# A change to a kernel

A Trainium2 kernel in raw Bass. Each change is traced through the code before it is run; then its result is given, and at the end why.

## The kernel

This version passes the check below. Parts that the changes do not touch are left out, as marked.

~~~python
from contextlib import ExitStack
import concourse.bass as bass
from concourse import mybir
F32 = mybir.dt.float32
BF16 = mybir.dt.bfloat16
ALU = mybir.AluOpType
ACT = mybir.ActivationFunctionType
AX_X = mybir.AxisListType.X
P = 128
HEADS = 16
DH = 64
HG = 4
GROUPS = HEADS // HG
SLOTS = 2 * GROUPS
QK_SCALE = 8.0
EPS = 1e-5
NORM_FLOOR_SQ = 1e-24
MASKED = -3.0e38
C_IDENT, C_SHIFT, C_BAND, C_ROTA, C_ROTB, C_CAUSAL, C_CUMSUM, C_ROWS, C_PICK, C_END = (
    0, 128, 256, 384, 512, 640, 768, 896, 900, 1924)
MH = 8
MD = 32
M_EPS = 1e-6
def live(index, total):
    return not isinstance(index, int) or 0 <= index < total
def due(count):
    return not isinstance(count, int) or count > 0
def program(nc, x, ctxt, gate_w, gate_b, mln_scale, consts, wqk, wv, q_scale, k_scale, wo, ln_g, ln_b, w1, b1, w2, b2, F, out):
    NB, S, D = x.shape
    L = wqk.shape[0]
    NPAIR = NB // 2
    NT = L * NPAIR
    TS = SLOTS * NT
    KC = D // P
    INNER = HEADS * DH
    GF = HG * DH
    OC = INNER // P
    FC = (F + P - 1) // P
    FREM = F - (FC - 1) * P
    fsize = [P] * (FC - 1) + [FREM]
    TOK = 2 * P
    with ExitStack() as ctx:
        def sb(name, shape, dt=F32):
            return ctx.enter_context(nc.sbuf_tensor(name, shape, dt))
        def ps(name):
            return ctx.enter_context(nc.psum_tensor(name, [P, 512], F32))
        def sem(name):
            return ctx.enter_context(nc.semaphore(name))
        pack = sb("pack", [P, C_END])
        ident = pack[:, C_IDENT:C_IDENT + P]
        shift = pack[:, C_SHIFT:C_SHIFT + P]
        rotA = pack[:, C_ROTA:C_ROTA + 2 * DH].rearrange("p (a d) -> p a d", a=2)
        rotB = pack[:, C_ROTB:C_ROTB + 2 * DH].rearrange("p (a d) -> p a d", a=2)
        ident_bf = sb("ident_bf", [P, P], BF16)
        band_bf = sb("band_bf", [P, 2, P], BF16)
        neghalf = sb("neghalf", [P, 8])
        qk_gain = sb("qk_gain", [P, L, 2, DH])
        lng_col = sb("lng_col", [P, L, KC])
        lnb_col = sb("lnb_col", [P, L, KC])
        b1_col = sb("b1_col", [P, L, 2, FC])
        b2_row = sb("b2_row", [P, L, D])
        Wqk = sb("Wqk", [P, GROUPS, KC, 2 * GF])
        Wv = sb("Wv", [P, GROUPS, KC, GF])
        Wo = sb("Wo", [P, OC, D])
        W1 = sb("W1", [P, FC, KC, 2, P])
        W2 = sb("W2", [P, FC, D])
        y = sb("y", [P, NB, D])
        x1 = sb("x1", [P, NB, D])
# ... lines 69 to 77 left out
        m_ve = sb("m_ve", [P, 1])
        m_rstd = sb("m_rstd", [P, 1])
        qln = [sb(f"qln{i}", [P, D]) for i in range(2)]
        cst = [sb(f"cst{i}", [P, D]) for i in range(2)]
        V33 = [sb(f"V33_{i}", [P, MH, MD + 1]) for i in range(2)]
# ... lines 83 to 89 left out
        csum = sb("csum", [P, MH])
        gg = sb("gg", [P, MH])
        gT = sb("gT", [MH, P])
        gmax = sb("gmax", [P, MH])
        mlog = sb("mlog", [P, MH])
        dm = sb("dm", [P, MH, P])
        Dm = sb("Dm", [P, MH, P])
        en = [sb(f"en{i}", [P, MH]) for i in range(2)]
        Cm = [sb(f"Cm{i}", [P, MH, P]) for i in range(2)]
        CT = sb("CT", [P, MH, P])
# ... lines 100 to 124 left out
        u2 = sb("u2", [P, 2 * GF])
        u = [sb(f"urot{i}", [P, 2 * GF]) for i in range(2)]
        qkT = [sb(f"qkT{i}", [P, 4, P]) for i in range(2)]
        mx = sb("mx", [P, HG])
        sc = [sb(f"sc{i}", [P, HG, P]) for i in range(2)]
        pr = [sb(f"pr{i}", [P, HG, P]) for i in range(2)]
        PTs = [sb(f"PTs{i}", [P, HG, P]) for i in range(2)]
        V65 = [sb(f"V65_{i}", [P, HG, DH + 1]) for i in range(4)]
        rec = sb("rec", [P, HG])
        O = [sb(f"O{i}", [P, GF]) for i in range(2)]
# ... lines 135 to 142 left out
        zT = sb("zT", [P, KC, TOK])
        gel = [sb(f"gel{i}", [P, TOK]) for i in range(2)]
        hT = sb("hT", [P, FC, TOK])
        ffo = sb("ffo", [P, D])
        bQK, bV, bPVO, bPT, bTR, bY = [ps(n) for n in ("bQK", "bV", "bPVO", "bPT", "bTR", "bY")]
        bSIM = ctx.enter_context(nc.psum_tensor("bSIM", [P, 2, 512], F32))
        sims = bSIM[:, :, 0:2 * P].rearrange("p r (i j) -> p r i j", i=2)
        const_in = sem("const_in")
        pool_const = sem("pool_const")
        dve_const = sem("dve_const")
        wqkv_in = [sem(f"wqkv_in{g}") for g in range(GROUPS)]
        wo_in = sem("wo_in")
        w1_in = [sem(f"w1_in{c}") for c in range(FC)]
# ... lines 156 to 163 left out
        gelu_ready, xts_ready, sh_ready, z_ready = [sem(n) for n in ("gelu_ready", "xts_ready", "sh_ready", "z_ready")]
        ssr_ready, ss_ready, qn_ready, u1_ready, mx_ready, sub_ready, rec_ready, on_ready = [
            sem(n) for n in ("ssr_ready", "ss_ready", "qn_ready", "u1_ready", "mx_ready", "sub_ready", "rec_ready", "on_ready")]
# ... lines 167 to 170 left out
        mq_bst, mq_mv, mq_ve, mq_rstd, mq_ready, mc_ready, mT_done, mT_ready, qm_ready = [
            sem(n) for n in ("mq_bst", "mq_mv", "mq_ve", "mq_rstd", "mq_ready", "mc_ready", "mT_done", "mT_ready", "qm_ready")]
        mg_done, gts_ready, nf_ready, ef_ready, lf_ready, logf_ready = [
            sem(n) for n in ("mg_done", "gts_ready", "nf_ready", "ef_ready", "lf_ready", "logf_ready")]
        cs_done, cs_ready, gg_ready, gT_done, gT_ready, mqk_done, gb_done, gmax_ready, dm_ready, mlog_ready = [
            sem(n) for n in ("cs_done", "cs_ready", "gg_ready", "gT_done", "gT_ready", "mqk_done", "gb_done", "gmax_ready",
                             "dm_ready", "mlog_ready")]
        Dm_ready, en_ready, Cm_ready, CT_done, CT_ready, v33_ready, mpv_done = [
            sem(n) for n in ("Dm_ready", "en_ready", "Cm_ready", "CT_done", "CT_ready", "v33_ready", "mpv_done")]
        nrm_ready, nrm2_ready, nrec_ready, hm_ready, mh_bst, mh_mv, mh_ve, mh_rstd, hn_ready, hs_ready = [
            sem(n) for n in ("nrm_ready", "nrm2_ready", "nrec_ready", "hm_ready", "mh_bst", "mh_mv", "mh_ve", "mh_rstd",
                             "hn_ready", "hs_ready")]
        nneg_ready = sem("nneg_ready")
        x1_ready, mf_bst, mf_mv, mf_ve, mf_rstd, res_ready = [
            sem(n) for n in ("x1_ready", "mf_bst", "mf_mv", "mf_ve", "mf_rstd", "res_ready")]
        block = ctx.enter_context(nc.Block())
        def m_sweep(eng, step):
            for b in range(4):
                step(b, b % 2)
            with eng.Fori(4, NB - 2, 2) as b:
                step(b, 0)
                step(b + 1, 1)
            for b in range(NB - 2, NB + 2):
                step(b, b % 2)
        def sweep(eng, body):
            body(0)
            body(1)
            with eng.Fori(2, NT) as n:
                body(n)
            body(NT)
            body(NT + 1)
        @block.sync
        def _(sp):
# ... lines 204 to 219 left out
            def load_layer(l):
                last = SLOTS * NPAIR * l - GROUPS
                for g in range(GROUPS):
                    if due(last + g + 1):
                        sp.wait_ge(v_done, last + g + 1)
                    sp.dma_start(Wqk[:, g], wqk[l, g]).then_inc(wqkv_in[g], 16)
                    sp.dma_start(Wv[:, g], wv[l, g]).then_inc(wqkv_in[g], 16)
                if due(NB * l):
                    sp.wait_ge(wo_done, NB * l)
                sp.dma_start(Wo[:], wo[l]).then_inc(wo_in, 16)
                for c in range(FC):
                    if due(FC * NPAIR * l - FC + c + 1):
                        sp.wait_ge(w1_done, FC * NPAIR * l - FC + c + 1)
                    sp.dma_start(W1[:, c], w1[l, c]).then_inc(w1_in[c], 16)
                if due(NB * l):
                    sp.wait_ge(w2_done, NB * l)
                sp.dma_start(W2[:], w2[l]).then_inc(w2_in, 16)
            load_layer(0)
            with sp.Fori(1, L) as l:
                load_layer(l)
            for i in range(4):
                sp.wait_ge(res_ready, i + 1)
                q = slice(i * NB // 4, (i + 1) * NB // 4)
                sp.dma_start(out[q].rearrange("b s d -> s b d"), y[:, q, :]).then_inc(out_done, 16)
            sp.wait_ge(out_done, 64)
        n_const = 8 + 3 * L + 3
        @block.tensor
        def _(pe):
            mm = nc.tensor.matmul
            def transpose_y(G, par, s):
                pe.wait_ge(ycur_ready, G + 1)
                if due(s - 2):
                    pe.wait_ge(pts_ready, s - 2)
                for c in range(KC):
                    last = nc.tensor.transpose(bPT[:, c * P:(c + 1) * P], ycur[par][:, c * P:(c + 1) * P], ident)
                last.then_inc(xt_done, 1)
            def body(n):
                layer = n // NPAIR
                for k in range(SLOTS):
# ... lines 259 to 285 left out
                    if k in (3, 7):
                        G = 2 * n + (1 if k == 3 else 2)
# ... lines 288 to 298 left out
                    if k == 6 and live(n - 1, NT):
                        if due(n):
                            pe.wait_ge(xn_ready, n)
                        if due(s - 2 if live(s - 3, TS) else 0):
                            pe.wait_ge(pts_ready, s - 2 if live(s - 3, TS) else 0)
                        for c in range(KC):
                            for b in range(2):
# ... lines 306 to 309 left out
                    if live(i, TS):
                        pe.wait_ge(qkt_ready, i + 1)
                        if due(i):
                            pe.wait_ge(sub_ready, i)
                        for r in range(2):
                            mm(bSIM[:, r, 0:2 * P], ident_bf[:], band_bf[:].rearrange("p h j -> p (h j)"), start=True,
                               stop=False, skip_group_check=True)
                        for h in range(HG):
                            r0 = DH * (h % 2)
                            last = mm(bSIM[:, h % 2, (h // 2) * P:(h // 2 + 1) * P], qkT[k % 2][r0:r0 + DH, h // 2, :],
                                      qkT[k % 2][r0:r0 + DH, 2 + h // 2, :], start=False, stop=h >= HG - 2,
                                      skip_group_check=True)
                        last.then_inc(sim_done, 1)
                    i = s - 3
                    if live(i, TS):
# ... lines 325 to 332 left out
                    G = 2 * n - 1 if k == 3 else 2 * n
# ... lines 334 to 341 left out
                    G = 2 * (n - 2) + (k - 4)
                    if k in (4, 5) and live(G, 2 * NT):
# ... lines 344 to 351 left out
                        else:
                            if due(NB + G):
                                pe.wait_ge(y_ready, NB + G)
                        for c in range(FC):
                            last = mm(bV[:, 0:D], hT[0:fsize[c], c, (k - 4) * P:(k - 3) * P], W2[0:fsize[c], c, :],
# ... lines 357 to 359 left out
                    if k not in (4, 5) and live(m, NT):
                        idx = FC * m + c1
                        if c1 == 0:
                            pe.wait_ge(z_ready, m + 1)
                        pe.wait_ge(w1_in[c1], 16 * (m // NPAIR + 1))
                        if due(idx):
                            pe.wait_ge(h_ready, idx)
                        for a in range(2):
                            for c in range(KC):
                                last = mm(bY[0:fsize[c1], a * TOK:(a + 1) * TOK], W1[:, c1, c, a, 0:fsize[c1]], zT[:, c, :],
                                          start=c == 0, stop=c == KC - 1)
                        last.then_inc(w1_done, 1)
                    i = s - 3
# ... lines 373 to 378 left out
                    if live(i, TS):
# ... lines 380 to 382 left out
                        if k in (3, 7):
                            G = 2 * n + (1 if k == 3 else 2)
# ... lines 385 to 403 left out
            def m_step(b, par):
                i = b - 1
                if live(i, NB):
                    pe.wait_ge(logf_ready, i + 1)
                    mm(bY[:, 0:MH], cumsum, logf[1 - par][:], start=True, stop=True).then_inc(cs_done, 1)
                if live(b, NB):
                    pe.wait_ge(mq_ready, b + 1)
                    pe.wait_ge(mc_ready, b + 1)
                    if live(b - 3, NB):
                        if due(b - 2):
# ... lines 414 to 417 left out
                        for c in range(KC):
                            last = nc.tensor.transpose(bQK[:, (a * KC + c) * P:(a * KC + c + 1) * P], src[:, c * P:(c + 1) * P], ident)
                    last.then_inc(mT_done, 1)
                i = b - 2
                if live(i, NB):
                    pe.wait_ge(Cm_ready, i + 1)
                    if due(i):
                        pe.wait_ge(CT_ready, i)
                    for h in range(MH):
                        bank = bPT if h < 4 else bTR
                        last = nc.tensor.transpose(bank[:, (h % 4) * P:(h % 4 + 1) * P], Cm[par][:, h, :], ident)
                    last.then_inc(CT_done, 1)
                i = b - 1
                if live(i, NB):
                    pe.wait_ge(gg_ready, i + 1)
                    if due(i):
                        pe.wait_ge(gT_ready, i)
                    nc.tensor.transpose(bPVO[0:MH, 0:P], gg[:], ident).then_inc(gT_done, 1)
                if live(b, NB):
                    pe.wait_ge(mT_ready, b + 1)
# ... lines 438 to 440 left out
                        src = qcT[par][:, c if c < 2 * KC else c - KC, :]
                        last = mm(bV[:, 0:2 * MH], src, Wg[:, c, :], start=c == 0, stop=c == 3 * KC - 1)
                    last.then_inc(mg_done, 1)
                i = b - 2
                if live(i, NB):
                    pe.wait_ge(CT_ready, i + 1)
                    pe.wait_ge(v33_ready, i + 1)
                    if due(b + 1 if live(b, NB) else 0):
                        pe.wait_ge(qm_ready, b + 1 if live(b, NB) else 0)
                    if due(i):
                        pe.wait_ge(hm_ready, i)
                    for h in range(MH):
                        last = mm(bQK[:, h * (MD + 1):(h + 1) * (MD + 1)], CT[:, h, :], V33[par][:, h, :], start=True, stop=True)
                    last.then_inc(mpv_done, 1)
                i = b - 1
                if live(i, NB):
                    if due(i if live(i - 1, NB) else 0):
                        pe.wait_ge(CT_ready, i if live(i - 1, NB) else 0)
                    pe.wait_ge(qm_ready, i + 1)
                    for h in range(MH):
# ... lines 461 to 481 left out
        def _(act):
            fn = nc.scalar.activation
            def evacuate_xT(G, par):
                act.wait_ge(xt_done, G + 1)
                if due(4 * (G - 1)):
                    act.wait_ge(v_done, 4 * (G - 1))
                fn(xT[par][:, 0, :], bPT[:, 0:P], ACT.Copy)
                fn(xT[par][:, 1, 1:P], bPT[:, P:2 * P - 1], ACT.Copy).then_inc(xts_ready, 1)
            def body(n):
                for k in range(SLOTS):
# ... lines 492 to 501 left out
                    if k in (3, 7):
                        G = 2 * n + (1 if k == 3 else 2)
# ... lines 504 to 522 left out
                    if live(i, TS):
                        act.wait_ge(sub_ready, i + 1)
                        if due(i - 1):
                            act.wait_ge(pt_done, i - 1)
                        fn(pr[k % 2][:], sc[k % 2][:], ACT.Exp).then_inc(exp_ready, 1)
                    m, c1 = (n - 1, k - 6) if k >= 6 else (n - 2, k + 2)
                    if k not in (4, 5) and live(m, NT):
# ... lines 530 to 532 left out
                        act.wait_ge(w1_done, idx + 1)
                        if due(idx - 1):
                            act.wait_ge(h_ready, idx - 1)
                        fn(gel[c1 % 2][0:f, :], bY[0:f, TOK:2 * TOK], ACT.Gelu, bias=b1_col[0:f, lm, 1, c1:c1 + 1]).then_inc(gelu_ready, 1)
                    i = s - 3
                    if live(i, TS):
                        act.wait_ge(ot_done, i + 1)
# ... lines 540 to 545 left out
                        g = (k + 1) % 4
                        fn(OTs[:, 2 * g:2 * g + 2, :].rearrange("p c t -> p (c t)"), bPVO[:, 0:GF], ACT.Copy).then_inc(ots_ready, 1)
                    i = s - 2
                    if live(i, TS):
                        act.wait_ge(pt_done, i + 1)
                        if due(i - 1):
                            act.wait_ge(pv_done, i - 1)
                        fn(PTs[k % 2][:].rearrange("p h t -> p (h t)"), bPT[:], ACT.Copy).then_inc(pts_ready, 1)
                    i = s - 1
                    if live(i, TS):
                        act.wait_ge(tr_done, i + 1)
                        if due(i - 1):
                            act.wait_ge(sim_done, i - 1)
                        fn(qkT[(k + 1) % 2][:].rearrange("p c t -> p (c t)"), bTR[:], ACT.Copy).then_inc(qkt_ready, 1)
            def m_step(b, par):
                if live(b, NB):
                    act.wait_ge(mT_done, b + 1)
                    if due(b - 1):
                        act.wait_ge(mqk_done, b - 1)
                    fn(qcT[par][:].rearrange("p c t -> p (c t)"), bQK[:], ACT.Copy).then_inc(mT_ready, 1)
                i = b - 2
                if live(i, NB):
                    act.wait_ge(CT_done, i + 1)
                    if due(i):
                        act.wait_ge(mpv_done, i)
                    fn(CT[:, 0:4].rearrange("p h t -> p (h t)"), bPT[:], ACT.Copy)
                    fn(CT[:, 4:8].rearrange("p h t -> p (h t)"), bTR[:], ACT.Copy).then_inc(CT_ready, 1)
                i = b - 1
                if live(i, NB):
                    act.wait_ge(gT_done, i + 1)
                    if due(i):
                        act.wait_ge(gb_done, i)
                    fn(gT[:], bPVO[0:MH, 0:P], ACT.Copy).then_inc(gT_ready, 1)
                if live(b, NB):
                    act.wait_ge(nf_ready, b + 1)
                    if due(b):
                        act.wait_ge(lf_ready, b)
                    fn(ef[:], nf[:], ACT.Exp).then_inc(ef_ready, 1)
                    act.wait_ge(ef_ready, b + 1)
                    if due(b):
                        act.wait_ge(logf_ready, b)
                    fn(lf[:], ef[:], ACT.Ln, bias=1.0).then_inc(lf_ready, 1)
                    act.wait_ge(mc_ready, b + 1)
                    if due(b - 1):
                        act.wait_ge(mpv_done, b - 1)
                    fn(V33[par][:, :, 0:MD], cst[par][:].rearrange("p (h d) -> p h d", h=MH), ACT.Copy).then_inc(v33_ready, 1)
                i = b - 1
                if live(i, NB):
                    act.wait_ge(dm_ready, i + 1)
                    if due(i):
                        act.wait_ge(Cm_ready, i)
                    fn(Dm[:], dm[:], ACT.Exp).then_inc(Dm_ready, 1)
                    act.wait_ge(mlog_ready, i + 1)
                    if due(i - 1):
                        act.wait_ge(nrm_ready, i - 1)
                    fn(en[1 - par][:], mlog[:], ACT.Exp, scale=-1.0).then_inc(en_ready, 1)
            act.wait_ge(dve_const, 3)
            m_sweep(act, m_step)
            evacuate_xT(0, 0)
            sweep(act, body)
        @block.vector
        def _(dve):
            V = nc.vector
            def residual(G):
                dve.wait_ge(wo_done, G + 1)
                dve.wait_ge(y_ready, G + 1)
                b = G % NB
                V.tensor_tensor(y[:, b, :], y[:, b, :], bV[:, 0:D], ALU.add).then_inc(y1_ready, 1)
            def final_add(G):
                b, lm = G % NB, G // NB
                dve.wait_ge(w2_done, G + 1)
                V.tensor_tensor(ffo[:], bV[:, 0:D], b2_row[:, lm, :], ALU.add).then_inc(ffo_ready, 1)
                dve.wait_ge(ffo_ready, G + 1)
                V.tensor_tensor(y[:, b, :], y[:, b, :], ffo[:], ALU.add).then_inc(y_ready, 1)
            def body(n):
                for k in range(SLOTS):
# ... lines 622 to 642 left out
                    if live(i, TS):
                        dve.wait_ge(sim_done, i + 1)
                        if due(i):
                            dve.wait_ge(sub_ready, i)
                        V.tensor_reduce(mx[:].rearrange("p (r i) -> p r i", r=2), sims, axis=AX_X, op=ALU.max).then_inc(mx_ready, 1)
                        dve.wait_ge(mx_ready, i + 1)
                        if due(i - 1):
                            dve.wait_ge(exp_ready, i - 1)
                        V.tensor_tensor(sc[k % 2][:].rearrange("p (r i) j -> p r i j", r=2), sims,
                                        mx[:].rearrange("p (r i) -> p r i", r=2).unsqueeze(3).broadcast_to([P, 2, 2, P]), ALU.subtract).then_inc(sub_ready, 1)
                    i = s - 3
                    if live(i, TS):
                        pv = bPVO[:, 0:HG * 65].rearrange("p (h d) -> p h d", h=HG)
                        dve.wait_ge(pv_done, i + 1)
                        if due(i):
                            dve.wait_ge(on_ready, i)
                        V.reciprocal(rec[:].unsqueeze(2), pv[:, :, DH:DH + 1]).then_inc(rec_ready, 1)
                        dve.wait_ge(rec_ready, i + 1)
                        if due(i - 1):
                            dve.wait_ge(ot_done, i - 1)
                        V.tensor_tensor(O[(k + 1) % 2][:].rearrange("p (h d) -> p h d", h=HG), pv[:, :, 0:DH],
                                        rec[:].unsqueeze(2).broadcast_to([P, HG, DH]), ALU.mult).then_inc(on_ready, 1)
                    if live(s, TS):
                        dve.wait_ge(rq_ready, s + 1)
# ... lines 667 to 702 left out
                    G = 2 * (n - 2) + (k - 4)
# ... lines 704 to 706 left out
                    if k not in (4, 5) and live(m, NT):
                        idx = FC * m + c1
                        lm = m // NPAIR
                        f = fsize[c1]
                        dve.wait_ge(gelu_ready, idx + 1)
                        if c1 == 0:
                            if due(2 * m):
                                dve.wait_ge(w2_done, 2 * m)
                        V.scalar_tensor_tensor(hT[0:f, c1, :], bY[0:f, 0:TOK], b1_col[0:f, lm, 0, c1:c1 + 1], gel[c1 % 2][0:f, :],
                                               op0=ALU.add, op1=ALU.mult).then_inc(h_ready, 1)
            dve.wait_ge(const_in, 16 * n_const)
            V.tensor_copy(ident_bf[:], ident)
            V.tensor_copy(band_bf[:], pack[:, C_BAND:C_BAND + P].unsqueeze(1).broadcast_to([P, 2, P])).then_inc(dve_const, 1)
            for i in range(2):
                V.memset(xT[i][:, 1, 0:1], 0.0)
            for i in range(4):
                last = V.memset(V65[i][:, :, DH:DH + 1], 1.0)
            last.then_inc(dve_const, 1)
            V.tensor_copy(causal_bf[:], pack[:, C_CAUSAL:C_CAUSAL + P].unsqueeze(1).broadcast_to([P, 4, P]))
            for i in range(2):
                V.memset(V33[i][:, :, MD:MD + 1], 1.0)
            V.memset(neghalf[:], -0.5).then_inc(dve_const, 1)
            def statistics(src, bst_, mv_, ve_, s_bst, s_mv, s_ve, count, freed):
                if due(freed[1]):
                    dve.wait_ge(freed[0], freed[1])
                V.memset(wait_carrier[:], 0.0)
                V.bn_stats(bst_[:], src).then_inc(s_bst, 1)
                dve.wait_ge(s_bst, count)
                V.memset(wait_carrier[:], 0.0)
                V.bn_aggr(mv_[:], bst_[:]).then_inc(s_mv, 1)
                dve.wait_ge(s_mv, count)
                V.tensor_scalar_add(ve_[:], mv_[:, 1:2], EPS).then_inc(s_ve, 1)
            def query_statistics(b):
                statistics(x1[:, b, :], m_bst, m_mv, m_ve, mq_bst, mq_mv, mq_ve, b + 1, (mq_ready, b))
            def query(b, par):
                dve.wait_ge(mq_rstd, b + 1)
                if due(b - 1):
                    dve.wait_ge(mT_done, b - 1)
                V.tensor_scalar(qln[par][:], x1[:, b, :], m_mv[:, 0:1], m_rstd[:, 0:1], ALU.subtract, ALU.mult).then_inc(mq_ready, 1)
            def m_step(b, par):
                i = b - 1
                if live(i, NB):
# ... lines 749 to 751 left out
                    if due(i):
                        dve.wait_ge(gT_done, i)
                    V.tensor_tensor(gg[:], gts[1 - par][:, 0:MH], bY[:, 0:MH], ALU.subtract).then_inc(gg_ready, 1)
                    V.tensor_copy(csum[:], bY[:, 0:MH]).then_inc(cs_ready, 1)
                if live(b, NB):
                    dve.wait_ge(mT_ready, b + 1)
                    if due(b - 1):
                        dve.wait_ge(mqk_done, b - 1)
                    for c in range(KC):
                        last = V.tensor_tensor(qm[par][:, 4 * c:4 * c + 4, :], bQK[:, c * P:(c + 1) * P].unsqueeze(1).broadcast_to([P, 4, P]),
# ... lines 762 to 764 left out
                    if due(b - 1):
                        dve.wait_ge(gg_ready, b - 1)
                    V.tensor_tensor(gts[par][:], bV[:, 0:2 * MH], gbias[:], ALU.add).then_inc(gts_ready, 1)
                    fg = gts[par][:, MH:2 * MH]
                    dve.wait_ge(gts_ready, b + 1)
# ... lines 770 to 777 left out
                if live(i, NB):
# ... lines 779 to 792 left out
                    if due(i):
                        dve.wait_ge(hn_ready, i)
                    V.tensor_tensor(hm[:].rearrange("p (h d) -> p h d", h=MH), hv[:, :, 0:MD],
                                    nrec[:].unsqueeze(2).broadcast_to([P, MH, MD]), ALU.mult).then_inc(hm_ready, 1)
                    dve.wait_ge(hm_ready, i + 1)
                    statistics(hm[:], h_bst, h_mv, h_ve, mh_bst, mh_mv, mh_ve, i + 1, (mh_rstd, i))
                i = b - 1
                if live(i, NB):
                    bands = bSIM[:].rearrange("p r (h t) -> p (r h) t", h=4)
                    dve.wait_ge(gb_done, i + 1)
                    if due(i):
                        dve.wait_ge(dm_ready, i)
                    V.tensor_reduce(gmax[:], bands, axis=AX_X, op=ALU.max).then_inc(gmax_ready, 1)
                    dve.wait_ge(gmax_ready, i + 1)
                    if due(i):
                        dve.wait_ge(Dm_ready, i)
                    V.tensor_tensor(dm[:], bands, gmax[:].unsqueeze(2).broadcast_to([P, MH, P]), ALU.subtract).then_inc(dm_ready, 1)
                    dve.wait_ge(cs_ready, i + 1)
                    if due(i):
                        dve.wait_ge(en_ready, i)
                    V.tensor_tensor(mlog[:], csum[:], gmax[:], ALU.add).then_inc(mlog_ready, 1)
                i = b - 2
                if live(i, NB):
                    dve.wait_ge(mh_rstd, i + 1)
                    V.tensor_scalar(hn[:], hm[:], h_mv[:, 0:1], h_rstd[:, 0:1], ALU.subtract, ALU.mult).then_inc(hn_ready, 1)
                    dve.wait_ge(hn_ready, i + 1)
                    V.tensor_tensor(hs[:], hn[:], mscale[:], ALU.mult).then_inc(hs_ready, 1)
                    dve.wait_ge(hs_ready, i + 1)
                    V.tensor_tensor(x1[:, i, :], x1[:, i, :], hs[:], ALU.add).then_inc(x1_ready, 1)
                i = b - 1
                if live(i, NB):
                    dve.wait_ge(Dm_ready, i + 1)
                    dve.wait_ge(mqk_done, i + 1)
                    if due(i - 1):
                        dve.wait_ge(CT_done, i - 1)
                    V.tensor_tensor(Cm[1 - par][:, 0:4].rearrange("p h t -> p (h t)"), bPT[:], Dm[:, 0:4].rearrange("p h t -> p (h t)"), ALU.mult)
                    V.tensor_tensor(Cm[1 - par][:, 4:8].rearrange("p h t -> p (h t)"), bTR[:], Dm[:, 4:8].rearrange("p h t -> p (h t)"), ALU.mult).then_inc(Cm_ready, 1)
                i = b - 2
                if live(i, NB):
                    dve.wait_ge(x1_ready, i + 1)
                    statistics(x1[:, i, :], f_bst, f_mv, f_ve, mf_bst, mf_mv, mf_ve, i + 1, (y_ready, i))
                if live(b + 1, NB):
                    query_statistics(b + 1)
                if live(i, NB):
                    dve.wait_ge(mf_rstd, i + 1)
                    V.tensor_scalar(y[:, i, :], x1[:, i, :], f_mv[:, 0:1], f_rstd[:, 0:1], ALU.subtract, ALU.mult).then_inc(y_ready, 1)
                if live(b + 1, NB):
                    query(b + 1, 1 - par)
            query_statistics(0)
            query(0, 0)
            m_sweep(dve, m_step)
            sweep(dve, body)
            for i in range(4):
                q = slice(i * NB // 4, (i + 1) * NB // 4)
                dve.wait_ge(y_ready, NB * L + (i + 1) * NB // 4)
                V.tensor_tensor(y[:, q, :], y[:, q, :], x1[:, q, :], ALU.add).then_inc(res_ready, 1)
        @block.gpsimd
        def _(pool):
            T = nc.gpsimd.tensor_tensor
            def stage_y(G, par):
                pool.wait_ge(y_ready, G + 1)
                if due(G - 1):
                    pool.wait_ge(xt_done, G - 1)
                nc.gpsimd.tensor_copy(ycur[par][:], y[:, G % NB, :]).then_inc(ycur_ready, 1)
            def body(n):
                for k in range(SLOTS):
# ... lines 859 to 888 left out
                    if k in (2, 6):
                        G = 2 * n + (1 if k == 2 else 2)
# ... lines 891 to 898 left out
            pool.wait_ge(const_in, 16 * n_const)
            pool.wait_ge(dve_const, 3)
            def inverse_root(ve_, rstd_, s_ve, s_rstd, count, used):
                pool.wait_ge(s_ve, count)
                if due(count - 1):
                    pool.wait_ge(used, count - 1)
                T(rstd_[:], ve_[:], neghalf[:, 0:1], ALU.pow).then_inc(s_rstd, 1)
            def context_copy(b, par):
                if due(b - 1):
                    pool.wait_ge(mT_done, b - 1)
                if due(b - 1):
                    pool.wait_ge(v33_ready, b - 1)
                nc.gpsimd.tensor_copy(cst[par][:], y[:, b, :]).then_inc(mc_ready, 1)
            def m_step(b, par):
                i = b - 2
                if live(i, NB):
                    inverse_root(h_ve, h_rstd, mh_ve, mh_rstd, i + 1, hn_ready)
                if live(b + 1, NB):
                    context_copy(b + 1, 1 - par)
                if live(i, NB):
                    inverse_root(f_ve, f_rstd, mf_ve, mf_rstd, i + 1, y_ready)
                if live(b + 1, NB):
                    inverse_root(m_ve, m_rstd, mq_ve, mq_rstd, b + 2, mq_ready)
            inverse_root(m_ve, m_rstd, mq_ve, mq_rstd, 1, mq_ready)
            context_copy(0, 0)
            m_sweep(pool, m_step)
# ... lines 925 to 939 left out
    pack = np.zeros((S, C_END), f)
# ... lines 941 to 952 left out
def lay_out(w):
    import numpy as np
    a = {k: np.ascontiguousarray(v) for k, v in w.items()}
    L, D, _ = a['Wqkv'].shape
    kc, inner, gf = D // P, HEADS * DH, HG * DH
    f = a['W2'].shape[1]
    fc = -(-f // P)
    qkv = a['Wqkv'].reshape(L, kc, P, 3, GROUPS, gf)
    qk = qkv[:, :, :, 0:2].transpose(0, 4, 2, 1, 3, 5).reshape(L, GROUPS, P, kc, 2 * gf)
    v = qkv[:, :, :, 2].transpose(0, 3, 2, 1, 4)
    wo = a['Wo'].reshape(L, inner // P, P, D).transpose(0, 2, 1, 3)
    w1 = np.zeros((L, D, 2, fc * P), a['W1'].dtype)
    w1[:, :, :, 0:f] = a['W1'].reshape(L, D, 2, f)
    w1 = w1.reshape(L, kc, P, 2, fc, P).transpose(0, 4, 2, 1, 3, 5)
    w2 = np.zeros((L, fc * P, D), a['W2'].dtype)
    w2[:, 0:f] = a['W2']
    w2 = w2.reshape(L, fc, P, D).transpose(0, 2, 1, 3)
    b1 = np.zeros((L, 2, fc * P), a['b1'].dtype)
    b1[:, :, 0:f] = a['b1'].reshape(L, 2, f)
    b1 = b1.reshape(L, 2, fc, P).transpose(3, 0, 1, 2)
    gates = np.stack([a['igate_w'], a['fgate_w']]).reshape(2 * MH, 3 * kc, P).transpose(2, 1, 0)
    gate_b = np.stack([a['igate_b'], a['fgate_b']]).reshape(1, 2 * MH)
    g, b = (a[k].reshape(L, kc, P).transpose(2, 0, 1) for k in ('ln_g', 'ln_b'))
    return dict(gate_w=gates, gate_b=gate_b, mln_scale=a['ln_scale'].reshape(1, D), wqk=qk, wv=v, q_scale=a['q_scale'], k_scale=a['k_scale'], wo=wo, ln_g=g, ln_b=b, w1=w1, b1=b1, w2=w2,
                b2=a['b2'])
def kernel(**inputs):
# ... lines 979 to 987 left out
    for name, a in w.items():
        a = _np.ascontiguousarray(a)
        arrays[f"in_{name}_dram"] = a
        args[name] = nc.dram_tensor(f"in_{name}_dram", a.shape, _mybir.dt.from_np(a.dtype), kind="ExternalInput").ap()
    shape = x.shape
    out = nc.dram_tensor("out_dram", shape, _mybir.dt.float32, kind="ExternalOutput").ap()
# ... lines 994 to 998 left out
~~~

## The check

Each version is built for the chip and then run in the instruction-level simulator with its race detector on. The run must end, and the outputs must be finite and agree with the reference within bounds. A version can fail by a data race, a semaphore race, a deadlock, NaN or inf, wrong values, a read of memory that it has not written, or a refusal by the build. The simulator fills memory that was never written with NaN and refuses most reads of bytes that still belong to an earlier tile.

## Change 1, to the kernel above

~~~diff
--- before.py
+++ after.py
@@ -16,6 +16,7 @@
 EPS = 1e-5
 NORM_FLOOR_SQ = 1e-24
 MASKED = -3.0e38
+GATE_ROW = 64
 C_IDENT, C_SHIFT, C_BAND, C_ROTA, C_ROTB, C_CAUSAL, C_CUMSUM, C_ROWS, C_PICK, C_END = (
     0, 128, 256, 384, 512, 640, 768, 896, 900, 1924)
 MH = 8
@@ -52,7 +53,7 @@
         rotA = pack[:, C_ROTA:C_ROTA + 2 * DH].rearrange("p (a d) -> p a d", a=2)
         rotB = pack[:, C_ROTB:C_ROTB + 2 * DH].rearrange("p (a d) -> p a d", a=2)
         ident_bf = sb("ident_bf", [P, P], BF16)
-        band_bf = sb("band_bf", [P, 2, P], BF16)
+        band = pack[:, C_BAND:C_BAND + P].unsqueeze(1).unsqueeze(1).broadcast_to([P, 2, 2, P])
         neghalf = sb("neghalf", [P, 8])
         qk_gain = sb("qk_gain", [P, L, 2, DH])
         lng_col = sb("lng_col", [P, L, KC])
@@ -62,7 +63,7 @@
         Wqk = sb("Wqk", [P, GROUPS, KC, 2 * GF])
         Wv = sb("Wv", [P, GROUPS, KC, GF])
         Wo = sb("Wo", [P, OC, D])
-        W1 = sb("W1", [P, FC, KC, 2, P])
+        W1 = sb("W1", [P, 2 * FC - 1, KC, P])
         W2 = sb("W2", [P, FC, D])
         y = sb("y", [P, NB, D])
         x1 = sb("x1", [P, NB, D])
@@ -125,6 +126,7 @@
         u2 = sb("u2", [P, 2 * GF])
         u = [sb(f"urot{i}", [P, 2 * GF]) for i in range(2)]
         qkT = [sb(f"qkT{i}", [P, 4, P]) for i in range(2)]
+        masked = sb("masked", [P, HG, P])
         mx = sb("mx", [P, HG])
         sc = [sb(f"sc{i}", [P, HG, P]) for i in range(2)]
         pr = [sb(f"pr{i}", [P, HG, P]) for i in range(2)]
@@ -180,6 +182,7 @@
         nrm_ready, nrm2_ready, nrec_ready, hm_ready, mh_bst, mh_mv, mh_ve, mh_rstd, hn_ready, hs_ready = [
             sem(n) for n in ("nrm_ready", "nrm2_ready", "nrec_ready", "hm_ready", "mh_bst", "mh_mv", "mh_ve", "mh_rstd",
                              "hn_ready", "hs_ready")]
+        masked_ready = sem("masked_ready")
         nneg_ready = sem("nneg_ready")
         x1_ready, mf_bst, mf_mv, mf_ve, mf_rstd, res_ready = [
             sem(n) for n in ("x1_ready", "mf_bst", "mf_mv", "mf_ve", "mf_rstd", "res_ready")]
@@ -230,7 +233,7 @@
                 for c in range(FC):
                     if due(FC * NPAIR * l - FC + c + 1):
                         sp.wait_ge(w1_done, FC * NPAIR * l - FC + c + 1)
-                    sp.dma_start(W1[:, c], w1[l, c]).then_inc(w1_in[c], 16)
+                    sp.dma_start(W1[:, 2 * c:min(2 * c + 2, 2 * FC - 1)], w1[l, :, 2 * c:min(2 * c + 2, 2 * FC - 1)]).then_inc(w1_in[c], 16)
                 if due(NB * l):
                     sp.wait_ge(w2_done, NB * l)
                 sp.dma_start(W2[:], w2[l]).then_inc(w2_in, 16)
@@ -310,15 +313,11 @@
                     if live(i, TS):
                         pe.wait_ge(qkt_ready, i + 1)
                         if due(i):
-                            pe.wait_ge(sub_ready, i)
-                        for r in range(2):
-                            mm(bSIM[:, r, 0:2 * P], ident_bf[:], band_bf[:].rearrange("p h j -> p (h j)"), start=True,
-                               stop=False, skip_group_check=True)
+                            pe.wait_ge(masked_ready, i)
                         for h in range(HG):
                             r0 = DH * (h % 2)
                             last = mm(bSIM[:, h % 2, (h // 2) * P:(h // 2 + 1) * P], qkT[k % 2][r0:r0 + DH, h // 2, :],
-                                      qkT[k % 2][r0:r0 + DH, 2 + h // 2, :], start=False, stop=h >= HG - 2,
-                                      skip_group_check=True)
+                                      qkT[k % 2][r0:r0 + DH, 2 + h // 2, :], start=True, stop=True)
                         last.then_inc(sim_done, 1)
                     i = s - 3
                     if live(i, TS):
@@ -364,9 +363,9 @@
                         pe.wait_ge(w1_in[c1], 16 * (m // NPAIR + 1))
                         if due(idx):
                             pe.wait_ge(h_ready, idx)
-                        for a in range(2):
+                        for a in range(2 if c1 < FC - 1 else 1):
                             for c in range(KC):
-                                last = mm(bY[0:fsize[c1], a * TOK:(a + 1) * TOK], W1[:, c1, c, a, 0:fsize[c1]], zT[:, c, :],
+                                last = mm(bY[:, a * TOK:(a + 1) * TOK], W1[:, 2 * c1 + a, c, :], zT[:, c, :],
                                           start=c == 0, stop=c == KC - 1)
                         last.then_inc(w1_done, 1)
                     i = s - 3
@@ -418,15 +417,6 @@
                         for c in range(KC):
                             last = nc.tensor.transpose(bQK[:, (a * KC + c) * P:(a * KC + c + 1) * P], src[:, c * P:(c + 1) * P], ident)
                     last.then_inc(mT_done, 1)
-                i = b - 2
-                if live(i, NB):
-                    pe.wait_ge(Cm_ready, i + 1)
-                    if due(i):
-                        pe.wait_ge(CT_ready, i)
-                    for h in range(MH):
-                        bank = bPT if h < 4 else bTR
-                        last = nc.tensor.transpose(bank[:, (h % 4) * P:(h % 4 + 1) * P], Cm[par][:, h, :], ident)
-                    last.then_inc(CT_done, 1)
                 i = b - 1
                 if live(i, NB):
                     pe.wait_ge(gg_ready, i + 1)
@@ -441,6 +431,15 @@
                         src = qcT[par][:, c if c < 2 * KC else c - KC, :]
                         last = mm(bV[:, 0:2 * MH], src, Wg[:, c, :], start=c == 0, stop=c == 3 * KC - 1)
                     last.then_inc(mg_done, 1)
+                i = b - 2
+                if live(i, NB):
+                    pe.wait_ge(Cm_ready, i + 1)
+                    if due(i):
+                        pe.wait_ge(CT_ready, i)
+                    for h in range(MH):
+                        bank = bPT if h < 4 else bTR
+                        last = nc.tensor.transpose(bank[:, (h % 4) * P:(h % 4 + 1) * P], Cm[par][:, h, :], ident)
+                    last.then_inc(CT_done, 1)
                 i = b - 2
                 if live(i, NB):
                     pe.wait_ge(CT_ready, i + 1)
@@ -533,7 +532,8 @@
                         act.wait_ge(w1_done, idx + 1)
                         if due(idx - 1):
                             act.wait_ge(h_ready, idx - 1)
-                        fn(gel[c1 % 2][0:f, :], bY[0:f, TOK:2 * TOK], ACT.Gelu, bias=b1_col[0:f, lm, 1, c1:c1 + 1]).then_inc(gelu_ready, 1)
+                        p0, t0 = (0, TOK) if c1 < FC - 1 else (GATE_ROW, 0)
+                        fn(gel[c1 % 2][0:f, :], bY[p0:p0 + f, t0:t0 + TOK], ACT.Gelu, bias=b1_col[p0:p0 + f, lm, 1, c1:c1 + 1]).then_inc(gelu_ready, 1)
                     i = s - 3
                     if live(i, TS):
                         act.wait_ge(ot_done, i + 1)
@@ -563,13 +563,6 @@
                     if due(b - 1):
                         act.wait_ge(mqk_done, b - 1)
                     fn(qcT[par][:].rearrange("p c t -> p (c t)"), bQK[:], ACT.Copy).then_inc(mT_ready, 1)
-                i = b - 2
-                if live(i, NB):
-                    act.wait_ge(CT_done, i + 1)
-                    if due(i):
-                        act.wait_ge(mpv_done, i)
-                    fn(CT[:, 0:4].rearrange("p h t -> p (h t)"), bPT[:], ACT.Copy)
-                    fn(CT[:, 4:8].rearrange("p h t -> p (h t)"), bTR[:], ACT.Copy).then_inc(CT_ready, 1)
                 i = b - 1
                 if live(i, NB):
                     act.wait_ge(gT_done, i + 1)
@@ -589,6 +582,13 @@
                     if due(b - 1):
                         act.wait_ge(mpv_done, b - 1)
                     fn(V33[par][:, :, 0:MD], cst[par][:].rearrange("p (h d) -> p h d", h=MH), ACT.Copy).then_inc(v33_ready, 1)
+                i = b - 2
+                if live(i, NB):
+                    act.wait_ge(CT_done, i + 1)
+                    if due(i):
+                        act.wait_ge(mpv_done, i)
+                    fn(CT[:, 0:4].rearrange("p h t -> p (h t)"), bPT[:], ACT.Copy)
+                    fn(CT[:, 4:8].rearrange("p h t -> p (h t)"), bTR[:], ACT.Copy).then_inc(CT_ready, 1)
                 i = b - 1
                 if live(i, NB):
                     act.wait_ge(dm_ready, i + 1)
@@ -644,12 +644,14 @@
                         dve.wait_ge(sim_done, i + 1)
                         if due(i):
                             dve.wait_ge(sub_ready, i)
-                        V.tensor_reduce(mx[:].rearrange("p (r i) -> p r i", r=2), sims, axis=AX_X, op=ALU.max).then_inc(mx_ready, 1)
+                        V.tensor_tensor(masked[:].rearrange("p (r i) j -> p r i j", r=2), sims, band, ALU.add).then_inc(masked_ready, 1)
+                        dve.wait_ge(masked_ready, i + 1)
+                        V.tensor_reduce(mx[:], masked[:], axis=AX_X, op=ALU.max).then_inc(mx_ready, 1)
                         dve.wait_ge(mx_ready, i + 1)
                         if due(i - 1):
                             dve.wait_ge(exp_ready, i - 1)
-                        V.tensor_tensor(sc[k % 2][:].rearrange("p (r i) j -> p r i j", r=2), sims,
-                                        mx[:].rearrange("p (r i) -> p r i", r=2).unsqueeze(3).broadcast_to([P, 2, 2, P]), ALU.subtract).then_inc(sub_ready, 1)
+                        V.tensor_tensor(sc[k % 2][:], masked[:], mx[:].unsqueeze(2).broadcast_to([P, HG, P]),
+                                        ALU.subtract).then_inc(sub_ready, 1)
                     i = s - 3
                     if live(i, TS):
                         pv = bPVO[:, 0:HG * 65].rearrange("p (h d) -> p h d", h=HG)
@@ -715,8 +717,7 @@
                         V.scalar_tensor_tensor(hT[0:f, c1, :], bY[0:f, 0:TOK], b1_col[0:f, lm, 0, c1:c1 + 1], gel[c1 % 2][0:f, :],
                                                op0=ALU.add, op1=ALU.mult).then_inc(h_ready, 1)
             dve.wait_ge(const_in, 16 * n_const)
-            V.tensor_copy(ident_bf[:], ident)
-            V.tensor_copy(band_bf[:], pack[:, C_BAND:C_BAND + P].unsqueeze(1).broadcast_to([P, 2, P])).then_inc(dve_const, 1)
+            V.tensor_copy(ident_bf[:], ident).then_inc(dve_const, 1)
             for i in range(2):
                 V.memset(xT[i][:, 1, 0:1], 0.0)
             for i in range(4):
@@ -753,6 +754,14 @@
                         dve.wait_ge(gT_done, i)
                     V.tensor_tensor(gg[:], gts[1 - par][:, 0:MH], bY[:, 0:MH], ALU.subtract).then_inc(gg_ready, 1)
                     V.tensor_copy(csum[:], bY[:, 0:MH]).then_inc(cs_ready, 1)
+                i = b - 2
+                if live(i, NB):
+                    dve.wait_ge(Dm_ready, i + 1)
+                    dve.wait_ge(mqk_done, i + 1)
+                    if due(i - 1):
+                        dve.wait_ge(CT_done, i - 1)
+                    V.tensor_tensor(Cm[par][:, 0:4].rearrange("p h t -> p (h t)"), bPT[:], Dm[:, 0:4].rearrange("p h t -> p (h t)"), ALU.mult)
+                    V.tensor_tensor(Cm[par][:, 4:8].rearrange("p h t -> p (h t)"), bTR[:], Dm[:, 4:8].rearrange("p h t -> p (h t)"), ALU.mult).then_inc(Cm_ready, 1)
                 if live(b, NB):
                     dve.wait_ge(mT_ready, b + 1)
                     if due(b - 1):
@@ -796,21 +805,8 @@
                                     nrec[:].unsqueeze(2).broadcast_to([P, MH, MD]), ALU.mult).then_inc(hm_ready, 1)
                     dve.wait_ge(hm_ready, i + 1)
                     statistics(hm[:], h_bst, h_mv, h_ve, mh_bst, mh_mv, mh_ve, i + 1, (mh_rstd, i))
-                i = b - 1
-                if live(i, NB):
-                    bands = bSIM[:].rearrange("p r (h t) -> p (r h) t", h=4)
-                    dve.wait_ge(gb_done, i + 1)
-                    if due(i):
-                        dve.wait_ge(dm_ready, i)
-                    V.tensor_reduce(gmax[:], bands, axis=AX_X, op=ALU.max).then_inc(gmax_ready, 1)
-                    dve.wait_ge(gmax_ready, i + 1)
-                    if due(i):
-                        dve.wait_ge(Dm_ready, i)
-                    V.tensor_tensor(dm[:], bands, gmax[:].unsqueeze(2).broadcast_to([P, MH, P]), ALU.subtract).then_inc(dm_ready, 1)
-                    dve.wait_ge(cs_ready, i + 1)
-                    if due(i):
-                        dve.wait_ge(en_ready, i)
-                    V.tensor_tensor(mlog[:], csum[:], gmax[:], ALU.add).then_inc(mlog_ready, 1)
+                if live(b + 1, NB):
+                    query_statistics(b + 1)
                 i = b - 2
                 if live(i, NB):
                     dve.wait_ge(mh_rstd, i + 1)
@@ -819,25 +815,31 @@
                     V.tensor_tensor(hs[:], hn[:], mscale[:], ALU.mult).then_inc(hs_ready, 1)
                     dve.wait_ge(hs_ready, i + 1)
                     V.tensor_tensor(x1[:, i, :], x1[:, i, :], hs[:], ALU.add).then_inc(x1_ready, 1)
-                i = b - 1
-                if live(i, NB):
-                    dve.wait_ge(Dm_ready, i + 1)
-                    dve.wait_ge(mqk_done, i + 1)
-                    if due(i - 1):
-                        dve.wait_ge(CT_done, i - 1)
-                    V.tensor_tensor(Cm[1 - par][:, 0:4].rearrange("p h t -> p (h t)"), bPT[:], Dm[:, 0:4].rearrange("p h t -> p (h t)"), ALU.mult)
-                    V.tensor_tensor(Cm[1 - par][:, 4:8].rearrange("p h t -> p (h t)"), bTR[:], Dm[:, 4:8].rearrange("p h t -> p (h t)"), ALU.mult).then_inc(Cm_ready, 1)
+                if live(b + 1, NB):
+                    query(b + 1, 1 - par)
                 i = b - 2
                 if live(i, NB):
                     dve.wait_ge(x1_ready, i + 1)
                     statistics(x1[:, i, :], f_bst, f_mv, f_ve, mf_bst, mf_mv, mf_ve, i + 1, (y_ready, i))
-                if live(b + 1, NB):
-                    query_statistics(b + 1)
+                i = b - 1
+                if live(i, NB):
+                    bands = bSIM[:].rearrange("p r (h t) -> p (r h) t", h=4)
+                    dve.wait_ge(gb_done, i + 1)
+                    if due(i):
+                        dve.wait_ge(dm_ready, i)
+                    V.tensor_reduce(gmax[:], bands, axis=AX_X, op=ALU.max).then_inc(gmax_ready, 1)
+                    dve.wait_ge(gmax_ready, i + 1)
+                    if due(i):
+                        dve.wait_ge(Dm_ready, i)
+                    V.tensor_tensor(dm[:], bands, gmax[:].unsqueeze(2).broadcast_to([P, MH, P]), ALU.subtract).then_inc(dm_ready, 1)
+                    dve.wait_ge(cs_ready, i + 1)
+                    if due(i):
+                        dve.wait_ge(en_ready, i)
+                    V.tensor_tensor(mlog[:], csum[:], gmax[:], ALU.add).then_inc(mlog_ready, 1)
+                i = b - 2
                 if live(i, NB):
                     dve.wait_ge(mf_rstd, i + 1)
                     V.tensor_scalar(y[:, i, :], x1[:, i, :], f_mv[:, 0:1], f_rstd[:, 0:1], ALU.subtract, ALU.mult).then_inc(y_ready, 1)
-                if live(b + 1, NB):
-                    query(b + 1, 1 - par)
             query_statistics(0)
             query(0, 0)
             m_sweep(dve, m_step)
@@ -910,15 +912,15 @@
                     pool.wait_ge(v33_ready, b - 1)
                 nc.gpsimd.tensor_copy(cst[par][:], y[:, b, :]).then_inc(mc_ready, 1)
             def m_step(b, par):
+                if live(b + 1, NB):
+                    context_copy(b + 1, 1 - par)
                 i = b - 2
                 if live(i, NB):
                     inverse_root(h_ve, h_rstd, mh_ve, mh_rstd, i + 1, hn_ready)
                 if live(b + 1, NB):
-                    context_copy(b + 1, 1 - par)
+                    inverse_root(m_ve, m_rstd, mq_ve, mq_rstd, b + 2, mq_ready)
                 if live(i, NB):
                     inverse_root(f_ve, f_rstd, mf_ve, mf_rstd, i + 1, y_ready)
-                if live(b + 1, NB):
-                    inverse_root(m_ve, m_rstd, mq_ve, mq_rstd, b + 2, mq_ready)
             inverse_root(m_ve, m_rstd, mq_ve, mq_rstd, 1, mq_ready)
             context_copy(0, 0)
             m_sweep(pool, m_step)
@@ -961,14 +963,19 @@
     qk = qkv[:, :, :, 0:2].transpose(0, 4, 2, 1, 3, 5).reshape(L, GROUPS, P, kc, 2 * gf)
     v = qkv[:, :, :, 2].transpose(0, 3, 2, 1, 4)
     wo = a['Wo'].reshape(L, inner // P, P, D).transpose(0, 2, 1, 3)
-    w1 = np.zeros((L, D, 2, fc * P), a['W1'].dtype)
-    w1[:, :, :, 0:f] = a['W1'].reshape(L, D, 2, f)
-    w1 = w1.reshape(L, kc, P, 2, fc, P).transpose(0, 4, 2, 1, 3, 5)
+    whole = (fc - 1) * P
+    w1 = np.zeros((L, D, 2 * fc - 1, P), a['W1'].dtype)
+    halves = a['W1'].reshape(L, D, 2, f)
+    w1[:, :, 0:2 * fc - 2] = halves[:, :, :, 0:whole].reshape(L, D, 2, fc - 1, P).transpose(0, 1, 3, 2, 4).reshape(L, D, 2 * fc - 2, P)
+    w1[:, :, 2 * fc - 2, 0:f - whole] = halves[:, :, 0, whole:]
+    w1[:, :, 2 * fc - 2, GATE_ROW:GATE_ROW + f - whole] = halves[:, :, 1, whole:]
+    w1 = w1.reshape(L, kc, P, 2 * fc - 1, P).transpose(0, 2, 3, 1, 4)
     w2 = np.zeros((L, fc * P, D), a['W2'].dtype)
     w2[:, 0:f] = a['W2']
     w2 = w2.reshape(L, fc, P, D).transpose(0, 2, 1, 3)
     b1 = np.zeros((L, 2, fc * P), a['b1'].dtype)
     b1[:, :, 0:f] = a['b1'].reshape(L, 2, f)
+    b1[:, 1, whole + GATE_ROW:whole + GATE_ROW + f - whole] = b1[:, 1, whole:f].copy()
     b1 = b1.reshape(L, 2, fc, P).transpose(3, 0, 1, 2)
     gates = np.stack([a['igate_w'], a['fgate_w']]).reshape(2 * MH, 3 * kc, P).transpose(2, 1, 0)
     gate_b = np.stack([a['igate_b'], a['fgate_b']]).reshape(1, 2 * MH)
~~~

### Trace

1. The hunks, in order.
- Constant `GATE_ROW = 64`.
- `band_bf` goes; `band` becomes a broadcast view of `pack`, [P,2,2,P].
- `W1` becomes [P, 2*FC-1, KC, P].
- New SBUF buffer `masked` [P, HG, P]; new semaphore `masked_ready`.
- sync: the `W1` DMA moves slots 2c and 2c+1, or only slot 2c for the last chunk.
- tensor `body`: the band matmuls into `bSIM` go; the four score matmuls take `start=True, stop=True`; the wait is on `masked_ready`.
- tensor `body`: the FFN matmuls write all partitions of `bY`; the last chunk has one pass.
- tensor `m_step`: the `Cm` transposes (`CT_done`) move behind the gate matmul (`mg_done`).
- scalar `body`: Gelu reads `bY` from partition 64 for the last chunk.
- scalar `m_step`: the two `CT` copies (`CT_ready`) move behind the `V33` copy (`v33_ready`).
- vector `body`: an add into `masked`, then the reduce and subtract read `masked`.
- vector constants: the `band_bf` copy goes; `dve_const` moves to the `ident_bf` copy.
- vector `m_step`: the `Cm` products move from step b-1's index to i = b-2 of the next step; query statistics, query and the `gmax`/`dm`/`mlog` block are reordered.
- gpsimd `m_step`: context copy first, the query root ahead of the final root.
- `lay_out`: `w1` and `b1` follow the new packing.

2. `band` and `dve_const`. Does the count still reach 3? The increments are on the `ident_bf` copy, the last `V65` memset and the `neghalf` memset: three. ACT and Pool wait for 3. `band` reads `pack`, and DVE has waited `const_in` for all constants. The add has one PSUM input, `sims`, and one SBUF input, which the Trainium skill's PSUM page permits for VectorE (at most one tensor input from PSUM).

3. Space. `masked` adds 4 * 128 * 4 = 2048 bytes; `band_bf` frees 2 * 128 * 2 = 512; `W1` frees KC * 512 bytes. With KC = 2 the net growth is about 512 bytes.

4. `W1` loading. Chunk c writes slots 2c and 2c+1, and the last writes slot 2*FC-2 only. PE reads `W1[:, 2 * c1 + a, c, :]` with a < 2, or a = 0 at the last chunk, after `w1_in[c1]`. The same slots, so the read is covered. The refill waits for `w1_done`, unchanged per chunk.

5. FFN last chunk. The host puts value columns at rows 0..f-1 and gate columns at `GATE_ROW`..64+f-1 of the last slot. ACT reads `bY[p0:p0 + f, t0:t0 + TOK]` with p0 = 64, t0 = 0, and bias `b1_col` from partition 64, where `b1[:, 1, whole + GATE_ROW:...]` was copied. DVE reads `bY[0:f, 0:TOK]`. Both need f at most 64. F comes from inputs whose sizes are not printed, so this remains a condition. `lay_out` would hold a shape mismatch for a larger f.

6. Scores. PE for slot i waits `masked_ready >= i`, so the add of slot i-1 has read `bSIM`. DVE writes `masked` for i after `sub_ready >= i`, so the preceding subtract has finished. Each reader waits on `masked_ready` or `mx_ready`. `start=True` per column block clears bits of the bank, but each of the four matmuls is a complete group, and clearing bits leaves data alone. This closes.

7. Vector `m_step`: does the moved `Cm` block pick the right buffer? At step b, i = b-2 has parity `par`, and PE reads `Cm[par]` for the same i. It waits `Dm_ready >= b-1`, produced at ACT's step b-1 end, and `mqk_done >= b-1`, produced at PE's step b-1. Both are from the preceding step. ACT's next `Dm` write waits `Cm_ready >= b-1`, met at DVE's step b. For b = 2: `Dm_ready >= 1`, `mqk_done >= 1`, met after step 1.

8. Query and roots. DVE order: h statistics, query statistics (b+1), `hn`, query, f statistics, `gmax` block, `y`. Pool order: context copy, h root, query root, f root. The roots are consumed in the same order as they are produced. Context copy(b+1) waits `mT_done >= b` and `v33_ready >= b`, which belong to steps up to b-1. No cycle arises there.

9. PE `m_step` for b = 2, in order: cumulative sum for i = 1; transposes for 2 (`mT_done` 3); `gT` for i = 1; gate matmul (`mg_done` 3) after `mT_ready >= 3`; `Cm` transposes for i = 0 after `Cm_ready >= 1`, giving `CT_done` 1; then `pe.wait_ge(CT_ready, i + 1)`, which is 1, ahead of the matmul that gives `mpv_done` 1. Nothing earlier raises `mpv_done`: at b = 0 and b = 1, i = b-2 is negative and `live` is false.

10. ACT `m_step` for b = 2, in the new order: `mT_ready` 3; `gT` for i = 1; the Exp and Ln of the forget gate, which follow DVE's `nf_ready` and do not need `mpv_done`; then
`if due(b - 1): act.wait_ge(mpv_done, b - 1)`, which is `mpv_done >= 1`, ahead of the `V33[0]` copy. Only behind that stands the moved block with `act.wait_ge(CT_done, i + 1)` and the copies that raise `CT_ready` to 1.

11. Can `mpv_done >= 1` be met before the `CT` copies? The value 1 is the increment for i = 0, and step 9 shows that PE holds it behind `CT_ready >= 1`. The increment of `CT_ready` sits on the second `CT` copy in ACT's stream, behind the very wait on `mpv_done`. Before the change the `CT` copies stood above the `V33` copy, so ACT raised `CT_ready` first and PE could finish. Now ACT waits for PE and PE waits for ACT.

12. Is the wait skipped at b = 2? `due(1)` is true, and `m_sweep` runs `for b in range(4)` as plain steps, so b = 2 is taken with NB above 2. The omitted lines in `m_step` sit in the PE and DVE functions; ACT's `m_step` is printed whole, and its stream order alone closes the cycle with PE's printed wait. DVE stalls too, at its `mpv_done` wait for i = 0.

13. Could a race come before this? Up to the stall only steps 0, 1 and part of 2 have run. The moved `Cm` write of i = 0 is guarded by `Dm_ready` and `mqk_done`, and PE's overwrite of `bPT` and `bTR` waits `Cm_ready >= 1`. The changed attention and FFN code lies in `sweep`, behind `m_sweep`, and is never reached.

14. Weighing: the cycle of steps 9 to 11 is certain on every schedule, since each engine executes its waits in stream order. The partition-64 operands and the f limit are lesser doubts, and only a build refusal over them could come first. The forecast is a hang in the third step of the mLSTM sweep, with ACT on `mpv_done >= 1` and PE on `CT_ready >= 1`.

Verdict before the run: it deadlocks (chance of passing: 2 in 100).

### Result

The version deadlocked.

~~~text
DeadlockException: Deadlock detected!
simulate(): machine quiescent with 9 timeline(s) still parked — deadlock:
  Core 0: PE waits for ACT, ACT waits for PE.
  The program has branches, so an instruction said to be still to come may never run.
  Core 0: PE is stuck at I-310 (EventSemaphore, just before kernel.py:452): CT_ready (Sem190) is 0 and must be >= 1. ACT I-2092 (Activation, kernel.py:591) would add 1, but comes 2 instructions after I-2089, where ACT is stuck; 7 more instructions would add to it.
  Core 0: ACT is stuck at I-2089 (Activation, kernel.py:584): mpv_done (Sem192) is 0 and must be >= 1. PE I-318 (Matmult, kernel.py:452) would add 1, but comes 8 instructions after I-310, where PE is stuck; 7 more instructions would add to it.
  Core 0: SP is stuck at I-5096 (FusedRegOps, just before kernel.py:228): v_done (Sem117) is 0 and must be >= 61. PE I-759 (Matmult, kernel.py:287) would add 1, but comes 378 instructions after I-310, where PE is stuck; 23 more instructions would add to it.
  Core 0: DVE is stuck at I-2978 (EventSemaphore, just before kernel.py:791): mpv_done (Sem192) is 0 and must be >= 1. PE I-318 (Matmult, kernel.py:452) would add 1, but comes 8 instructions after I-310, where PE is stuck; 7 more instructions would add to it.
  Core 0: PL is stuck at I-4539 (TensorTensor, kernel.py:907): mh_ve (S
~~~

## Trying a fix

Steps 9 to 11 found this: PE I-310 awaits `CT_ready` >= 1 from ACT I-2092, while ACT I-2089 awaits `mpv_done` >= 1 from PE I-318. The repair must put only the `CT` copies before the `V33` wait, keeping the gate work first. The PL line is cut.

~~~diff
--- before.py
+++ after.py
@@ -579,15 +579,16 @@
                         act.wait_ge(logf_ready, b)
                     fn(lf[:], ef[:], ACT.Ln, bias=1.0).then_inc(lf_ready, 1)
+                i = b - 2
+                if live(i, NB):
+                    act.wait_ge(CT_done, i + 1)
+                    if due(i):
+                        act.wait_ge(mpv_done, i)
+                    fn(CT[:, 0:4].rearrange("p h t -> p (h t)"), bPT[:], ACT.Copy)
+                    fn(CT[:, 4:8].rearrange("p h t -> p (h t)"), bTR[:], ACT.Copy).then_inc(CT_ready, 1)
+                if live(b, NB):
                     act.wait_ge(mc_ready, b + 1)
                     if due(b - 1):
                         act.wait_ge(mpv_done, b - 1)
                     fn(V33[par][:, :, 0:MD], cst[par][:].rearrange("p (h d) -> p h d", h=MH), ACT.Copy).then_inc(v33_ready, 1)
-                i = b - 2
-                if live(i, NB):
-                    act.wait_ge(CT_done, i + 1)
-                    if due(i):
-                        act.wait_ge(mpv_done, i)
-                    fn(CT[:, 0:4].rearrange("p h t -> p (h t)"), bPT[:], ACT.Copy)
-                    fn(CT[:, 4:8].rearrange("p h t -> p (h t)"), bTR[:], ACT.Copy).then_inc(CT_ready, 1)
                 i = b - 1
                 if live(i, NB):
~~~

At step b, ACT raises `CT_ready` to b-1 before awaiting `mpv_done` b-1. PE then needs only `v33_ready` b-1 from earlier steps, besides `qm_ready` b+1 and `hm_ready` b-2, neither behind the `V33` copy. Counts and space stay unchanged. The remaining risks are the attention and packed FFN code, never reached in the failing run, the unprinted F, and left-out guards at the sweep boundary. The printed orders close, so a pass is likelier than not. Chance of passing: 84 in 100.

The patched version passed the check.

The pass confirms the order cure; it was not run on a chip. ACT now reaches both blocks, and no order is given up: where both are live, the `V33` wait already needs this step's `CT_ready`. "must put only the `CT` copies" is false: by the printed lines, `V33` behind the `Dm`/`en` block would also serve. That neither `qm_ready` nor `hm_ready` stands behind the `V33` copy rested partly on left-out DVE lines; the pass bears it out. "packed FFN code, never reached" is false: `load_layer(0)` had issued the `W1` DMAs. The rewrites passed together, none proven alone.

## Why change 1 failed

The deciding rule comes from the code and the run: an engine's stream does not pass an unmet wait, so an increment behind a wait cannot help to meet it. In the kernel before the change the `CT` copies stood above the `V33` copy, and that order alone protected these lines. A chip would hang too: the Trainium skill's hang page lists unsatisfiable semaphore waits as a cause, though this was not run on a chip.

The trace in hindsight. The trace's forecast was right. Steps 9 to 11 decided it, and step 12 confirmed that the wait is active. One sentence is too wide: step 13 says that the changed FFN code is never reached, but the changed `W1` DMA stands in `load_layer`, and SP's wait for `v_done` >= 61 belongs to a later layer, so `load_layer(0)` had already issued it; the verdict does not rest on this. Step 10's reading that the forget-gate Exp and Ln do not need `mpv_done` rested partly on left-out DVE lines; ACT's arrival at I-2089 bears it out. Step 5's doubt, f at most 64 and the partition-64 operands, was left open. The patched version leaves those lines as they are and passed, so the check accepts them for this input; behaviour on a chip was not run.

To carry over. When a block that raises a semaphore moves down an engine's stream, check each wait it now stands behind: if the increment that meets such a wait needs the moved increment first, directly or through further engines, those engines deadlock at the first trip where these waits are all active.
